# A change to a kernel

A Trainium2 kernel in raw Bass. Each change is traced through the code before it is run; then its result is given, and at the end why.

## The inputs

From the reference program:

~~~python
kernel_name = 'mk_adj_ffn_d1_adj_r2_b0a72b'
~~~

The reference program's inputs, by name, type and shape:

~~~text
x: float32 [64, 128, 256]
adj: float32 [64, 128, 128]
L0_gnn_Wv: float32 [256, 256]
L0_gnn_bv: float32 [256]
L0_gnn_aw: float32 [512, 1]
L0_gnn_ab: float32 [1]
L0_gnn_Wk: float32 [3, 256, 256]
L0_gnn_bk: float32 [3, 256]
L0_ffn_W_fc1: float32 [512, 256]
L0_ffn_b_fc1: float32 [512]
L0_ffn_W_in: float32 [2048, 512]
L0_ffn_conv_w: float32 [1024, 4]
L0_ffn_conv_b: float32 [1024]
L0_ffn_W_xproj: float32 [64, 1024]
L0_ffn_W_dt: float32 [1024, 32]
L0_ffn_b_dt: float32 [1024]
L0_ffn_A_log: float32 [1024, 16]
L0_ffn_D: float32 [1024]
L0_ffn_W_out: float32 [512, 1024]
L0_ffn_W_fc2: float32 [256, 512]
L0_ffn_b_fc2: float32 [256]
~~~

## The kernel

This version passes the check below. Parts that the changes do not touch are left out, as marked.

~~~python
from contextlib import ExitStack
import concourse.bass as bass
from concourse import mybir
F32 = mybir.dt.float32
ALU = mybir.AluOpType
ACT = mybir.ActivationFunctionType
BATCH, L, DIM = 64, 128, 256
P = 128
INNER = 1024
STATE = 16
RANK = 32
TAPS = 4
HID = 512
HOPS = 3
PAIR = 2
GROUPS = BATCH // PAIR
T = PAIR * L
KC = DIM // P
HC = HID // P
J = INNER // P
PROJ = RANK + 2 * STATE
SU = 4
Q = STATE // SU
U = J * Q
SLOTS = 4
EPS_LN = 1e-5
EPS_ROW = 1e-12
EARLY = (27, 29)
LATE = (2, 5, 9, 13, 17, 21)
Z_STEPS = (2, 3, 5, 7, 11, 13, 14, 15)
ACT_LEAD, POOL_LAG, PE_LAG = 2, 0, 1
def build(nc, x, adjT, w_inT, w_fc1, w_out, w_fc2T, w_vT, aw, bv, ab, wk, bk, b_fc1, conv_w, conv_b,
          w_xT, w_dtT, b_dt, a_log, skip, b_fc2, ident_in, out):
    bc_dram = nc.dram_tensor("bc_dram", [2, 2, STATE * T], F32).ap()
    x1_dram = nc.dram_tensor("x1_dram", [GROUPS, P, PAIR * DIM], F32).ap()
    with ExitStack() as ctx:
        def sb(name, shape):
            return ctx.enter_context(nc.sbuf_tensor(name, shape, F32))
        def sem(name):
            return ctx.enter_context(nc.semaphore(name))
        wxz = sb("wxz", [P, KC, 2 * INNER])
        wo = sb("wo", [P, J, DIM])
        wx = sb("wx", [P, J, PROJ])
        rows = sb("rows", [P, INNER])
        wks = sb("wks", [P, HOPS, KC, DIM])
        wi_rep = sb("wi_rep", [P, KC, P])
        wj_rep = sb("wj_rep", [P, KC, P])
        ident = sb("ident", [P, P])
        decay = sb("decay", [P, J, STATE])
        bxz = sb("bxz", [P, 2 * J])
        chan = sb("chan", [P, TAPS + 3, J])
        c0 = sb("c0", [P, 1])
        one_col = sb("one_col", [P, 1])
        halfs = sb("halfs", [P, PAIR])
        ones3 = rows[32:32 + HOPS, PAIR * DIM:PAIR * DIM + P]
        one1 = rows[64:65, PAIR * DIM:PAIR * DIM + P]
        wdt = rows[0:RANK, :]
        bk_row = rows[32:32 + HOPS, 0:PAIR * DIM]
        bo_row = rows[64:65, 0:PAIR * DIM]
        bc = sb("bc", [P, 2, 2, STATE, T])
        delta = sb("delta", [P, 2, J, T])
# ... lines 62 to 66 left out
        st = sb("st", [P, SLOTS, SU, T])
        upad = sb("upad", [P, 2, PAIR, L + TAPS - 1])
        yv = sb("yv", [P, 2, T])
        dbc = sb("dbc", [PROJ, T])
# ... lines 71 to 85 left out
        def bank(name, shape):
            return ctx.enter_context(nc.psum_tensor(name, shape, F32))
        y_ps = bank("y_ps", [P, 2, 512])
        u_ps = bank("u_ps", [P, 2, T])
        z_ps = bank("z_ps", [P, 4, T])
        o_ps = bank("o_ps", [P, PAIR, DIM])
        g0 = bank("g0", [P, 512])
        g1 = bank("g1", [P, 512])
# ... lines 94 to 97 left out
        def staged(*dims):
            n = 1
            for d in dims:
                n *= d
            v = stage[:, at[0]:at[0] + n]
            at[0] += n
            return v
        s_winT = staged(HC, 2 * INNER).rearrange("p (c e) -> p c e", c=HC)
        s_fc1 = staged(HC, DIM).rearrange("p (c e) -> p c e", c=HC)
        s_wout = staged(HC, INNER).rearrange("p (c e) -> p c e", c=HC)
        s_fc2T = staged(HC, DIM).rearrange("p (c e) -> p c e", c=HC)
        s_wvT = staged(KC, DIM).rearrange("p (c e) -> p c e", c=KC)
        s_awrep = staged(2 * KC, P).rearrange("p (c e) -> p c e", c=2 * KC)
        s_aw = staged(2 * KC)
        s_bv = staged(KC)
        s_bvrep = staged(KC, P).rearrange("p (c e) -> p c e", c=KC)
        s_bfc1 = staged(HC)
        s_ab = staged(1)
        s_alog = staged(J * STATE).rearrange("p (j s) -> p j s", j=J)
        names = """stands w_loaded memsets reps_made prep_mm prep_ev decay_exp decay_neg
        x_loaded adj_loaded stats aggr veps_made rstd_made normed transposed xT_made xnT_made
        e_mm e_biased e_leaky e_exp alpha_made u1_mm rowsum_eps rinv_made x1k_made u1T_mm u1T_made u2T_mm u2T_made
        h0_mm h_mm h0_made h_summed x1_made x1_stored x1_reloaded
        u_mm z_mm u_biased taps silu_u silu_z proj_mm dbc_made bc_stored b_loaded c_loaded
        dt_mm abs_relu soft_exp soft_ln delta_made du_made
        decays injected scanned c_times summed y_skip y_gated out_mm finished out_stored"""
        S = {n: sem(n) for n in names.split()}
        def wait(eng, name, value):
            if isinstance(value, int) and value <= 0:
                return
            eng.wait_ge(S[name], value)
        def stand(eng):
            eng.sem_inc(S["stands"], 1)
        def walk(eng, body, tail):
            body(eng, -2, 0, False, False, True)
            body(eng, -1, 1, False, True, True)
            body(eng, 0, 0, True, True, True)
            with eng.Fori(0, (GROUPS - 4) // 2) as i:
                body(eng, i * 2 + 1, 1, True, True, True)
                body(eng, i * 2 + 2, 0, True, True, True)
            body(eng, GROUPS - 3, 1, True, True, True)
            body(eng, GROUPS - 2, 0, True, True, False)
            body(eng, GROUPS - 1, 1, True, False, False)
            tail(eng, GROUPS, 0)
        def has_previous(k):
            return not (isinstance(k, int) and k <= 0)
        block = ctx.enter_context(nc.Block())
        @block.sync
        def _(sp):
            loads = [
                (s_wvT, w_vT), (s_aw, aw), (s_bv, bv), (s_ab[64:65, :], ab), (s_bfc1, b_fc1),
                (ident[:, :], ident_in), (wks[:, :, :, :], wk),
                (rows[32:32 + HOPS, 0:DIM], bk), (rows[32:32 + HOPS, DIM:2 * DIM], bk),
                (s_winT, w_inT), (s_fc1, w_fc1), (s_alog, a_log),
                (chan[:, 0:TAPS, :], conv_w), (chan[:, TAPS, :], conv_b), (chan[:, TAPS + 1, :], b_dt),
                (chan[:, TAPS + 2, :], skip),
                (wx[:, :, :], w_xT), (wdt, w_dtT), (s_wout, w_out), (s_fc2T, w_fc2T),
                (rows[64:65, 0:DIM], b_fc2), (rows[64:65, DIM:2 * DIM], b_fc2),
            ]
            for dst, src in loads:
                sp.dma_start(dst, src).then_inc(S["w_loaded"], 16)
            def body(sp, k, p, scan, dense, graph):
                g = k + 2
                if graph:
                    wait(sp, "x1_stored", 16 * g)
                    stand(sp)
                    wait(sp, "normed", 2 * g)
                    stand(sp)
                    sp.dma_start(xg[:, :, :], x[bass.ds(g * PAIR, PAIR)].rearrange("b t d -> t b d")
                                 if not isinstance(g, int) else
                                 x[g * PAIR:(g + 1) * PAIR].rearrange("b t d -> t b d")).then_inc(S["x_loaded"], 16)
                    wait(sp, "alpha_made", g)
                    stand(sp)
                    sp.dma_start(adjt[:, :, :], adjT[bass.ds(g * PAIR, PAIR)].rearrange("b j i -> j b i")
                                 if not isinstance(g, int) else
                                 adjT[g * PAIR:(g + 1) * PAIR].rearrange("b j i -> j b i")).then_inc(S["adj_loaded"], 16)
                if has_previous(k) and scan:
                    store_out(sp, k - 1)
                if scan:
                    wait(sp, "out_stored", 16 * k)
                    stand(sp)
                    sp.dma_start(last_x[:, :, :].rearrange("p b d -> p (b d)"),
                                 x1_dram[bass.ds(k, 1)].rearrange("a p n -> (a p) n")
                                 if not isinstance(k, int) else x1_dram[k]).then_inc(S["x1_reloaded"], 16)
                if dense:
                    g = k + 1
                    r = 1 - p
                    wait(sp, "dbc_made", g + 1)
                    stand(sp)
                    wait(sp, "b_loaded", 16 * g)
                    stand(sp)
                    sp.dma_start(bc_dram[r].rearrange("a (s t) -> (a s) t", s=STATE),
                                 dbc[RANK:PROJ, :]).then_inc(S["bc_stored"], 16)
                    wait(sp, "bc_stored", 16 * g + 16)
                    stand(sp)
                    wait(sp, "injected", U * (g - 1))
                    stand(sp)
                    sp.dma_start(bc[:, r, 0, :, :].rearrange("p s t -> p (s t)"),
                                 bc_dram[r, 0:1].to_broadcast([P, STATE * T])).then_inc(S["b_loaded"], 16)
                    wait(sp, "c_times", U * (g - 1))
                    stand(sp)
                    sp.dma_start(bc[:, r, 1, :, :].rearrange("p s t -> p (s t)"),
                                 bc_dram[r, 1:2].to_broadcast([P, STATE * T])).then_inc(S["c_loaded"], 16)
                if graph:
                    g = k + 2
                    wait(sp, "x1_made", g + 1)
                    stand(sp)
                    sp.dma_start(x1_dram[bass.ds(g, 1)].rearrange("a p n -> (a p) n")
                                 if not isinstance(g, int) else x1_dram[g],
                                 xg[:, :, :].rearrange("p b d -> p (b d)")).then_inc(S["x1_stored"], 16)
            def store_out(sp, g):
                wait(sp, "finished", g + 1)
                stand(sp)
                sp.dma_start(out[bass.ds(g * PAIR, PAIR)].rearrange("b t d -> t b d")
                             if not isinstance(g, int) else
                             out[g * PAIR:(g + 1) * PAIR].rearrange("b t d -> t b d"),
                             last_x[:, :, :]).then_inc(S["out_stored"], 16)
            def tail(sp, k, p):
                store_out(sp, k - 1)
                sp.wait_ge(S["out_stored"], 16 * GROUPS)
                sp.wait_ge(S["x1_stored"], 16 * GROUPS)
                sp.wait_ge(S["bc_stored"], 16 * GROUPS)
            walk(sp, body, tail)
        WLOADS = 22
        @block.gpsimd
        def _(pool):
            def body(pool, k, p, scan, dense, graph):
                r = 1 - p
                gd, gn = k + 1, k + 2
                for v in range(U):
                    if graph and v in (2, 26):
                        n = 2 * gn + (v == 26)
                        wait(pool, "aggr", n + 1)
                        stand(pool)
                        nc.gpsimd.tensor_scalar(veps[:, :], mv[:, :, 1], EPS_LN, None, ALU.add)\
                            .then_inc(S["veps_made"], 1)
                        wait(pool, "veps_made", n + 1)
                        nc.gpsimd.tensor_tensor(rstd[:, :], veps[:, :], halfs[:, :], ALU.pow)\
                            .then_inc(S["rstd_made"], 1)
                    if scan:
                        gate(pool, k, p, v)
                        if v >= POOL_LAG:
                            c_product(pool, k, p, v - POOL_LAG)
                        elif has_previous(k):
                            c_product(pool, k - 1, r, v + U - POOL_LAG)
                    if dense and v in EARLY:
                        step_size(pool, gd, r, EARLY.index(v))
                    if v in LATE and scan:
                        step_size(pool, k, p, len(EARLY) + LATE.index(v))
            def step_size(pool, g, r, j):
                if j == 0:
                    wait(pool, "soft_ln", g + 1)
                nc.gpsimd.tensor_tensor(delta[:, r, j, :], delta[:, r, j, :], du[:, r, j, :], ALU.add)\
                    .then_inc(S["delta_made"], 1)
                wait(pool, "delta_made", J * g + j + 1)
                nc.gpsimd.tensor_tensor(du[:, r, j, :], delta[:, r, j, :], u[:, r, j, :], ALU.mult)\
                    .then_inc(S["du_made"], 1)
            def gate(pool, k, p, v):
                if v % Q != 3:
                    return
                j = v // Q - 1
                if j < 0:
                    if not has_previous(k):
                        return
                    k, p, j = k - 1, 1 - p, J - 1
                wait(pool, "y_skip", J * k + j + 1)
                nc.gpsimd.tensor_tensor(zs[:, p, j, :], zs[:, p, j, :], yv[:, j % 2, :], ALU.mult)\
                    .then_inc(S["y_gated"], 1)
            def c_product(pool, k, p, v):
                if v == 0:
                    wait(pool, "c_loaded", 16 * k + 16)
                wait(pool, "scanned", U * k + v + 1)
                sl, q = v % SLOTS, v % Q
                nc.gpsimd.tensor_tensor(st[:, sl, :, :], st[:, sl, :, :], bc[:, p, 1, SU * q:SU * q + SU, :],
                                        ALU.mult).then_inc(S["c_times"], 1)
            def tail(pool, k, p):
                for v in range(POOL_LAG):
                    c_product(pool, k - 1, 1 - p, v + U - POOL_LAG)
                gate(pool, k, p, 3)
            walk(pool, body, tail)
        @block.scalar
        def _(act):
            act.wait_ge(S["w_loaded"], 16 * WLOADS)
            nc.scalar.activation(decay[:, :, :], s_alog, ACT.Exp).then_inc(S["decay_exp"], 1)
            act.wait_ge(S["prep_mm"], 1)
            nc.scalar.activation(wj_rep[:, :, :], g0[:, 0:KC * P].rearrange("p (c e) -> p c e", c=KC), ACT.Copy)
            nc.scalar.activation(wi_rep[:, :, :], g0[:, KC * P:2 * KC * P].rearrange("p (c e) -> p c e", c=KC),
                                 ACT.Copy)
            nc.scalar.activation(c0[:, :], g1[:, 0:1], ACT.Copy)
            nc.scalar.activation(bxz[:, :], g1[:, 16:16 + 2 * J], ACT.Copy).then_inc(S["prep_ev"], 1)
            n = 0
            for c in range(KC):
                for e in range(2 * INNER // 512):
                    act.wait_ge(S["prep_mm"], 2 + n)
                    nc.scalar.activation(wxz[:, c, 512 * e:512 * e + 512], (g0, g1)[n % 2][:, :], ACT.Copy)\
                        .then_inc(S["prep_ev"], 1)
                    n += 1
            for j in range(J):
                act.wait_ge(S["prep_mm"], 2 + n)
                nc.scalar.activation(wo[:, j, :], (g0, g1)[n % 2][:, 0:DIM], ACT.Copy).then_inc(S["prep_ev"], 1)
                n += 1
            def decays(act, k, p, v):
                j, q, sl = v // Q, v % Q, v % SLOTS
                if v == 0 and isinstance(k, int) and k == 0:
                    act.wait_ge(S["decay_neg"], 1)
                if q == 0:
                    wait(act, "delta_made", J * k + j + 1)
                wait(act, "scanned", U * k + v + 1 - SLOTS)
                for s in range(SU):
                    a = nc.scalar.activation(
                        dec[:, sl, s, :].rearrange("p (b t) -> p b t", b=PAIR)[:, :, 1:],
                        delta[:, p, j, :].rearrange("p (b t) -> p b t", b=PAIR)[:, :, 1:],
                        ACT.Exp, scale=decay[:, j, SU * q + s:SU * q + s + 1])
                a.then_inc(S["decays"], 1)
            def body(act, k, p, scan, dense, graph):
                r = 1 - p
                if scan:
                    for v in range(ACT_LEAD):
                        decays(act, k, p, v)
                for v in range(U):
                    if scan and v + ACT_LEAD < U:
                        decays(act, k, p, v + ACT_LEAD)
                    if dense:
                        dense_act(act, k + 1, r, v)
                    if graph:
                        graph_act(act, k + 2, p, v)
            def silu_half(act, g, r, h):
                b = slice(4 * h, 4 * h + 4)
                wait(act, "taps", TAPS * (J * g + 4 * h + 4))
                nc.scalar.activation(u[:, r, b, :], u[:, r, b, :], ACT.Silu).then_inc(S["silu_u"], 1)
                wait(act, "z_mm", J * g + 4 * h + 4)
                wait(act, "out_mm", J * (g - 1))
                for j in range(4 * h, 4 * h + 4):
                    a = nc.scalar.activation(zs[:, r, j, :], z_ps[:, j % 4, :], ACT.Silu,
                                             bias=bxz[:, J + j:J + j + 1])
                a.then_inc(S["silu_z"], 1)
            def dense_act(act, g, r, v):
                if v % 2 == 1 and v < 2 * J:
                    j = v // 2
                    wait(act, "u_mm", J // 2 * g + j // 2 + 1)
                    wait(act, "taps", TAPS * (J * g + j - 1))
                    nc.scalar.activation(upad[:, j % 2, :, TAPS - 1:],
                                         u_ps[:, j % 2, :].rearrange("p (b t) -> p b t", b=PAIR),
                                         ACT.Identity, bias=bxz[:, j:j + 1]).then_inc(S["u_biased"], 1)
                if v == 10:
                    silu_half(act, g, r, 0)
                if v == 18:
                    silu_half(act, g, r, 1)
                if v == 20:
                    wait(act, "proj_mm", g + 1)
                    wait(act, "bc_stored", 16 * g)
                    nc.scalar.activation(dbc[:, :], x_ps, ACT.Copy).then_inc(S["dbc_made"], 1)
                if 22 <= v < 22 + J // 2:
                    for j in range(2 * (v - 22), 2 * (v - 22) + 2):
                        wait(act, "dt_mm", J // 2 * g + j // 2 + 1)
                        if j == 0:
                            wait(act, "injected", U * (g - 1))
                        bias = chan[:, TAPS + 1, j:j + 1]
                        nc.scalar.activation(delta[:, r, j, :], d_ps[:, j % 4, :], ACT.Abs, bias=bias)
                        nc.scalar.activation(du[:, r, j, :], d_ps[:, j % 4, :], ACT.Relu, bias=bias)\
                            .then_inc(S["abs_relu"], 1)
                if v == 26:
                    wait(act, "abs_relu", J * g + J)
                    nc.scalar.activation(delta[:, r, :, :], delta[:, r, :, :], ACT.Exp, scale=-1.0)\
                        .then_inc(S["soft_exp"], 1)
                    wait(act, "soft_exp", g + 1)
                    nc.scalar.activation(delta[:, r, :, :], delta[:, r, :, :], ACT.Ln, bias=1.0)\
                        .then_inc(S["soft_ln"], 1)
            def graph_act(act, g, p, v):
                if v == 5:
                    wait(act, "transposed", 2 * g + 1)
                    nc.scalar.activation(xT[:, :, :].rearrange("p c t -> p (c t)"), g0[:, :], ACT.Copy)\
                        .then_inc(S["xT_made"], 1)
                if v == 7:
                    wait(act, "e_mm", g + 1)
                    nc.scalar.activation(att[:, :, :].rearrange("p b i -> p (b i)"), g0[:, 0:PAIR * L],
                                         ACT.Identity, bias=c0[:, 0:1]).then_inc(S["e_biased"], 1)
                if v == 9:
                    wait(act, "e_leaky", g + 1)
                    nc.scalar.activation(att[:, :, :], att[:, :, :], ACT.Exp).then_inc(S["e_exp"], 1)
                if v == 13:
                    wait(act, "rinv_made", g + 1)
                    for b in range(PAIR):
                        a = nc.scalar.activation(x1k[:, b, :], g0[:, b * DIM:(b + 1) * DIM], ACT.Copy,
                                                 scale=rinv[:, b:b + 1])
                    a.then_inc(S["x1k_made"], 1)
                if v == 14:
                    wait(act, "u1T_mm", g + 1)
                    nc.scalar.activation(u1T[:, :, :].rearrange("p c t -> p (c t)"), g1[:, :], ACT.Copy)\
                        .then_inc(S["u1T_made"], 1)
                if v == 16:
                    wait(act, "u2T_mm", g + 1)
                    nc.scalar.activation(u2T.rearrange("p c t -> p (c t)"), g0[:, :], ACT.Copy)\
                        .then_inc(S["u2T_made"], 1)
                if v == 21:
                    wait(act, "h0_mm", g + 1)
                    nc.scalar.activation(x1k[:, :, :].rearrange("p b d -> p (b d)"), g1[:, :], ACT.Copy)\
                        .then_inc(S["h0_made"], 1)
                if v == 29:
                    wait(act, "transposed", 2 * g + 2)
                    wait(act, "z_mm", J * (g - 1))
                    nc.scalar.activation(xnT[:, p, :, :].rearrange("p c t -> p (c t)"), g1[:, :], ACT.Copy)\
                        .then_inc(S["xnT_made"], 1)
            walk(act, body, lambda act, k, p: None)
        @block.tensor
        def _(pe):
            pe.wait_ge(S["w_loaded"], 16 * WLOADS)
            pe.wait_ge(S["reps_made"], 2)
            pe.wait_ge(S["memsets"], 2)
            for half in range(2):
                for c in range(KC):
                    for m in range(KC):
                        nc.tensor.matmul(g0[:, (half * KC + c) * P:(half * KC + c + 1) * P],
                                         s_wvT[:, m, c * P:(c + 1) * P], s_awrep[:, half * KC + m, :],
                                         start=(m == 0), stop=(m == KC - 1))
            for h in range(2 * KC):
                nc.tensor.matmul(g1[:, 0:1], s_bvrep[:, h % KC, :], s_aw[:, h:h + 1],
                                 start=(h == 0), stop=False)
            nc.tensor.matmul(g1[:, 0:1], one1, s_ab[64:65, :], start=False, stop=True)
            for j in range(2 * J):
                for m in range(HC):
                    mm = nc.tensor.matmul(g1[:, 16 + j:17 + j], s_winT[:, m, j * P:(j + 1) * P], s_bfc1[:, m:m + 1],
                                          start=(m == 0), stop=(m == HC - 1))
            mm.then_inc(S["prep_mm"], 1)
            n = 0
            for c in range(KC):
                for e in range(2 * INNER // 512):
                    pe.wait_ge(S["prep_ev"], max(1, n))
                    for m in range(HC):
                        mm = nc.tensor.matmul((g0, g1)[n % 2][:, :], s_fc1[:, m, c * P:(c + 1) * P],
                                              s_winT[:, m, 512 * e:512 * e + 512],
                                              start=(m == 0), stop=(m == HC - 1))
                    mm.then_inc(S["prep_mm"], 1)
                    n += 1
            for j in range(J):
                pe.wait_ge(S["prep_ev"], n)
                for m in range(HC):
                    mm = nc.tensor.matmul((g0, g1)[n % 2][:, 0:DIM], s_wout[:, m, j * P:(j + 1) * P],
                                          s_fc2T[:, m, :], start=(m == 0), stop=(m == HC - 1))
                mm.then_inc(S["prep_mm"], 1)
                n += 1
            pe.wait_ge(S["prep_ev"], n + 1)
            def body(pe, k, p, scan, dense, graph):
                r = 1 - p
                for v in range(U):
                    if dense:
                        dense_pe(pe, k + 1, r, v)
                    if graph:
                        graph_pe(pe, k + 2, p, v)
                    if scan:
                        project_out(pe, k, p, v)
                        if v >= PE_LAG:
                            state_sum(pe, k, p, v - PE_LAG)
                        elif has_previous(k):
                            state_sum(pe, k - 1, r, v + U - PE_LAG)
            def state_sum(pe, k, p, v):
                j, q, sl = v // Q, v % Q, v % SLOTS
                wait(pe, "c_times", U * k + v + 1)
                if q == 0:
                    wait(pe, "y_skip", J * k + j - 1)
                for s in range(SU):
                    mm = nc.tensor.matmul(y_ps[:, j % 2, 0:T], ident[:, :], st[:, sl, s, :],
                                          start=(q == 0 and s == 0), stop=(q == Q - 1 and s == SU - 1))
                mm.then_inc(S["summed"], 1)
            def project_out(pe, k, p, v):
                if v % Q != 1:
                    return
                j = v // Q - 2
                if j < 0:
                    if not has_previous(k):
                        return
                    k, p, j = k - 1, 1 - p, j + J
                if j == 0:
                    wait(pe, "finished", k)
                    nc.tensor.matmul(o_ps[:, :, :].rearrange("p b d -> p (b d)"), one1, bo_row,
                                     start=True, stop=False, skip_group_check=True)
                wait(pe, "y_gated", J * k + j + 1)
                for b in range(PAIR):
                    mm = nc.tensor.matmul(o_ps[:, b, :], zs[:, p, j, b * L:(b + 1) * L], wo[:, j, :],
                                          start=False, stop=(j == J - 1), skip_group_check=True)
                mm.then_inc(S["out_mm"], 1)
            def dense_pe(pe, g, r, v):
                if v % 4 == 0 and v < 2 * J:
                    wait(pe, "xnT_made", g + 1)
                    wait(pe, "u_biased", J * g + v // 2)
                    if v == 0:
                        wait(pe, "dbc_made", g)
                    for j in (v // 2, v // 2 + 1):
                        for c in range(KC):
                            mm = nc.tensor.matmul(u_ps[:, j % 2, :], wxz[:, c, j * P:(j + 1) * P],
                                                  xnT[:, r, c, :], start=(c == 0), stop=(c == KC - 1))
                    mm.then_inc(S["u_mm"], 1)
                if v in Z_STEPS:
                    j = Z_STEPS.index(v)
                    if j == 0:
                        wait(pe, "abs_relu", J * g)
                    wait(pe, "silu_z", 2 * g + j // 4)
                    for c in range(KC):
                        mm = nc.tensor.matmul(z_ps[:, j % 4, :], wxz[:, c, INNER + j * P:INNER + (j + 1) * P],
                                              xnT[:, r, c, :], start=(c == 0), stop=(c == KC - 1))
                    mm.then_inc(S["z_mm"], 1)
                if v in (17, 19):
                    h = int(v == 19)
                    wait(pe, "silu_u", 2 * g + h + 1)
                    if h == 0:
                        wait(pe, "u_biased", J * g + J)
                    for j in range(4 * h, 4 * h + 4):
                        mm = nc.tensor.matmul(x_ps, wx[:, j, :], u[:, r, j, :], start=(j == 0), stop=(j == J - 1))
                    if h == 1:
                        mm.then_inc(S["proj_mm"], 1)
                if 21 <= v < 21 + J // 2:
                    m = v - 21
                    wait(pe, "dbc_made", g + 1)
                    if m == 0:
                        wait(pe, "silu_z", 2 * g + 2)
                    if m >= 2:
                        wait(pe, "abs_relu", J * g + 2 * m - 2)
                    for j in (2 * m, 2 * m + 1):
                        mm = nc.tensor.matmul(d_ps[:, j % 4, :], wdt[:, j * P:(j + 1) * P], dbc[0:RANK, :],
                                              start=True, stop=True)
                    mm.then_inc(S["dt_mm"], 1)
# ... lines 519 to 585 left out
            def tail(pe, k, p):
                for v in range(Q + 2):
                    project_out(pe, k, p, v)
                    if v < PE_LAG:
                        state_sum(pe, k - 1, 1 - p, v + U - PE_LAG)
            walk(pe, body, tail)
        @block.vector
        def _(dve):
            nc.vector.memset(one_col[:, :], 1.0)
            nc.vector.memset(ones3, 1.0)
            nc.vector.memset(one1, 1.0)
            nc.vector.memset(halfs[:, :], -0.5).then_inc(S["memsets"], 1)
            nc.vector.memset(dec[:, :, :, :], 0.0)
            nc.vector.memset(upad[:, :, :, :], 0.0).then_inc(S["memsets"], 1)
            dve.wait_ge(S["w_loaded"], 16 * WLOADS)
            nc.vector.tensor_copy(s_awrep, s_aw[:, :, None].to_broadcast([P, 2 * KC, P])).then_inc(S["reps_made"], 1)
            nc.vector.tensor_copy(s_bvrep, s_bv[:, :, None].to_broadcast([P, KC, P])).then_inc(S["reps_made"], 1)
            dve.wait_ge(S["decay_exp"], 1)
            nc.vector.tensor_scalar(decay[:, :, :], decay[:, :, :], -1.0, None, ALU.mult).then_inc(S["decay_neg"], 1)
            def inject(dve, k, p, v):
                j, q, sl = v // Q, v % Q, v % SLOTS
                if v == 0:
                    wait(dve, "b_loaded", 16 * k + 16)
                if q == 0:
                    wait(dve, "du_made", J * k + j + 1)
                wait(dve, "summed", U * k + v + 1 - SLOTS)
                nc.vector.tensor_tensor(st[:, sl, :, :], du[:, p, j, None, :].to_broadcast([P, SU, T]),
                                        bc[:, p, 0, SU * q:SU * q + SU, :], ALU.mult).then_inc(S["injected"], 1)
            def scan_unit(dve, k, p, v):
                sl = v % SLOTS
                wait(dve, "decays", U * k + v + 1)
                wait(dve, "injected", U * k + v + 1)
                flat = st[:, sl, :, :].rearrange("p s t -> p (s t)")
                nc.vector.tensor_tensor_scan(flat, dec[:, sl, :, :].rearrange("p s t -> p (s t)"), flat, 0.0,
                                             ALU.mult, ALU.add).then_inc(S["scanned"], 1)
            def skip_term(dve, k, p, v):
                if v % Q != 2:
                    return
                j = v // Q - 1
                if j < 0:
                    if not has_previous(k):
                        return
                    k, p, j = k - 1, 1 - p, J - 1
                wait(dve, "summed", U * k + Q * (j + 1))
                wait(dve, "y_gated", J * k + j - 1)
                nc.vector.scalar_tensor_tensor(yv[:, j % 2, :], u[:, p, j, :], chan[:, TAPS + 2, j:j + 1],
                                               y_ps[:, j % 2, 0:T], ALU.mult, ALU.add).then_inc(S["y_skip"], 1)
            def finish(dve, k):
                wait(dve, "out_mm", J * k + J)
                wait(dve, "x1_reloaded", 16 * k + 16)
                nc.vector.tensor_tensor(last_x[:, :, :], o_ps[:, :, :], last_x[:, :, :], ALU.add)\
                    .then_inc(S["finished"], 1)
            def tap(dve, g, r, v, second):
                if not 2 <= v < 2 * J + 2:
                    return
                j = v // 2 - 1
                m = 2 * (v % 2) + second
                n = TAPS * (J * g + j) + m
                dst = u[:, r, j, :].rearrange("p (b t) -> p b t", b=PAIR)
                src = upad[:, j % 2, :, m:m + L]
                if m == 0:
                    wait(dve, "u_biased", J * g + j + 1)
                    nc.vector.tensor_scalar(dst, src, chan[:, 0, j:j + 1], chan[:, TAPS, j:j + 1],
                                            ALU.mult, ALU.add).then_inc(S["taps"], 1)
                else:
                    wait(dve, "taps", n)
                    nc.vector.scalar_tensor_tensor(dst, src, chan[:, m, j:j + 1], dst, ALU.mult, ALU.add)\
                        .then_inc(S["taps"], 1)
            def graph_dve(dve, g, v, late):
                if (v, late) in ((1, 0), (25, 0)):
                    second = v == 25
                    if second:
                        wait(dve, "x1_made", g + 1)
                    else:
                        wait(dve, "x_loaded", 16 * g + 16)
                    for b in range(PAIR):
                        a = nc.vector.bn_stats(bstat[:, b, :], xg[:, b, :])
                    a.then_inc(S["stats"], 1)
                if (v, late) in ((1, 1), (25, 1)):
                    second = v == 25
                    wait(dve, "stats", 2 * g + 1 + second)
                    stand(dve)
                    for b in range(PAIR):
                        a = nc.vector.bn_aggr(mv[:, b, :], bstat[:, b, :])
                    a.then_inc(S["aggr"], 1)
                if (v, late) in ((3, 0), (27, 0)):
                    second = v == 27
                    wait(dve, "rstd_made", 2 * g + 1 + second)
                    if second:
                        wait(dve, "h_mm", g + 1)
                    else:
                        wait(dve, "transposed", 2 * g)
                    for b in range(PAIR):
                        a = nc.vector.tensor_scalar(xn[:, b, :], xg[:, b, :], mv[:, b, 0:1], rstd[:, b:b + 1],
                                                    ALU.subtract, ALU.mult)
                    a.then_inc(S["normed"], 1)
                if (v, late) == (8, 0):
                    wait(dve, "e_biased", g + 1)
                    nc.vector.scalar_tensor_tensor(att[:, :, :], att[:, :, :], 0.2, att[:, :, :],
                                                   ALU.mult, ALU.max).then_inc(S["e_leaky"], 1)
                if (v, late) == (10, 0):
                    wait(dve, "e_exp", g + 1)
                    wait(dve, "adj_loaded", 16 * g + 16)
                    nc.vector.tensor_tensor(att[:, :, :], att[:, :, :], adjt[:, :, :], ALU.mult)\
                        .then_inc(S["alpha_made"], 1)
                if (v, late) == (12, 0):
                    wait(dve, "u1_mm", g + 1)
                    nc.vector.tensor_scalar(rowsum[:, :], g1[:, 0:PAIR], EPS_ROW, None, ALU.add)\
                        .then_inc(S["rowsum_eps"], 1)
                    wait(dve, "rowsum_eps", g + 1)
                    nc.vector.reciprocal(rinv[:, :], rowsum[:, :]).then_inc(S["rinv_made"], 1)
                if (v, late) == (24, 0):
                    wait(dve, "h0_made", g + 1)
                    wait(dve, "h_mm", g + 1)
                    for b in range(PAIR):
                        a = nc.vector.scalar_tensor_tensor(x1k[:, b, :], g0[:, b * DIM:(b + 1) * DIM],
                                                           rinv[:, b:b + 1], x1k[:, b, :], ALU.mult, ALU.add)
                    a.then_inc(S["h_summed"], 1)
                if (v, late) == (24, 1):
                    wait(dve, "h_summed", g + 1)
                    nc.vector.scalar_tensor_tensor(xg[:, :, :], x1k[:, :, :], 0.0, xg[:, :, :],
                                                   ALU.max, ALU.add).then_inc(S["x1_made"], 1)
            def body(dve, k, p, scan, dense, graph):
                r = 1 - p
                if scan:
                    inject(dve, k, p, 0)
                for v in range(U):
                    if dense:
                        tap(dve, k + 1, r, v, 0)
                    if scan and v + 1 < U:
                        inject(dve, k, p, v + 1)
                    if dense:
                        tap(dve, k + 1, r, v, 1)
                    if graph:
                        graph_dve(dve, k + 2, v, 0)
                    if scan:
                        scan_unit(dve, k, p, v)
                        skip_term(dve, k, p, v)
                        if v == 7 and has_previous(k):
                            finish(dve, k - 1)
                    if graph:
                        graph_dve(dve, k + 2, v, 1)
            def tail(dve, k, p):
                skip_term(dve, k, p, 2)
                finish(dve, k - 1)
            walk(dve, body, tail)
def kernel(**inputs):
# ... lines 733 to 736 left out
    def chunks(w):
        return w.reshape(w.shape[0] // P, P, *w.shape[1:]).swapaxes(0, 1)
# ... lines 739 to 753 left out
    for name, v in ins.items():
        v = np.ascontiguousarray(v)
        arrays[name + "_dram"] = v
        args[name] = nc.dram_tensor(name + "_dram", v.shape, mybir.dt.from_np(v.dtype), kind="ExternalInput").ap()
    out = nc.dram_tensor("out_dram", (BATCH, L, DIM), F32, kind="ExternalOutput").ap()
# ... lines 759 to 762 left out
~~~

## The check

Each version is built for the chip and then run in the instruction-level simulator with its race detector on. The run must end, and the outputs must be finite and agree with the reference within bounds. A version can fail by a data race, a semaphore race, a deadlock, NaN or inf, wrong values, a read of memory that it has not written, or a refusal by the build. The simulator fills memory that was never written with NaN and refuses most reads of bytes that still belong to an earlier tile.

## Change 1, to the kernel above

~~~diff
--- before.py
+++ after.py
@@ -49,6 +49,7 @@
         decay = sb("decay", [P, J, STATE])
         bxz = sb("bxz", [P, 2 * J])
         chan = sb("chan", [P, TAPS + 3, J])
+        bconv = sb("bconv", [P, J])
         c0 = sb("c0", [P, 1])
         one_col = sb("one_col", [P, 1])
         halfs = sb("halfs", [P, PAIR])
@@ -114,7 +115,7 @@
         s_bfc1 = staged(HC)
         s_ab = staged(1)
         s_alog = staged(J * STATE).rearrange("p (j s) -> p j s", j=J)
-        names = """stands w_loaded memsets reps_made prep_mm prep_ev decay_exp decay_neg
+        names = """stands w_graph w_dense memsets reps_made attn_mm attn_made fold_mm folded bconv_made decay_exp decay_neg
         x_loaded adj_loaded stats aggr veps_made rstd_made normed transposed xT_made xnT_made
         e_mm e_biased e_leaky e_exp alpha_made u1_mm rowsum_eps rinv_made x1k_made u1T_mm u1T_made u2T_mm u2T_made
         h0_mm h_mm h0_made h_summed x1_made x1_stored x1_reloaded
@@ -142,20 +143,21 @@
         def has_previous(k):
             return not (isinstance(k, int) and k <= 0)
         block = ctx.enter_context(nc.Block())
+        GRAPH_LOADS = [
+            (s_wvT, w_vT), (s_aw, aw), (s_bv, bv), (s_ab[64:65, :], ab), (ident[:, :], ident_in),
+            (wks[:, :, :, :], wk), (rows[32:32 + HOPS, 0:DIM], bk), (rows[32:32 + HOPS, DIM:2 * DIM], bk),
+        ]
+        DENSE_LOADS = [
+            (s_fc1, w_fc1), (s_winT, w_inT), (s_bfc1, b_fc1), (s_alog, a_log),
+            (chan[:, 0:TAPS, :], conv_w), (chan[:, TAPS, :], conv_b), (chan[:, TAPS + 1, :], b_dt),
+            (chan[:, TAPS + 2, :], skip), (wx[:, :, :], w_xT), (wdt, w_dtT), (s_wout, w_out), (s_fc2T, w_fc2T),
+            (rows[64:65, 0:DIM], b_fc2), (rows[64:65, DIM:2 * DIM], b_fc2),
+        ]
+        FOLDS = KC * (2 * INNER // 512)
         @block.sync
         def _(sp):
-            loads = [
-                (s_wvT, w_vT), (s_aw, aw), (s_bv, bv), (s_ab[64:65, :], ab), (s_bfc1, b_fc1),
-                (ident[:, :], ident_in), (wks[:, :, :, :], wk),
-                (rows[32:32 + HOPS, 0:DIM], bk), (rows[32:32 + HOPS, DIM:2 * DIM], bk),
-                (s_winT, w_inT), (s_fc1, w_fc1), (s_alog, a_log),
-                (chan[:, 0:TAPS, :], conv_w), (chan[:, TAPS, :], conv_b), (chan[:, TAPS + 1, :], b_dt),
-                (chan[:, TAPS + 2, :], skip),
-                (wx[:, :, :], w_xT), (wdt, w_dtT), (s_wout, w_out), (s_fc2T, w_fc2T),
-                (rows[64:65, 0:DIM], b_fc2), (rows[64:65, DIM:2 * DIM], b_fc2),
-            ]
-            for dst, src in loads:
-                sp.dma_start(dst, src).then_inc(S["w_loaded"], 16)
+            for dst, src in GRAPH_LOADS:
+                sp.dma_start(dst, src).then_inc(S["w_graph"], 16)
             def body(sp, k, p, scan, dense, graph):
                 g = k + 2
                 if graph:
@@ -218,7 +220,6 @@
                 sp.wait_ge(S["x1_stored"], 16 * GROUPS)
                 sp.wait_ge(S["bc_stored"], 16 * GROUPS)
             walk(sp, body, tail)
-        WLOADS = 22
         @block.gpsimd
         def _(pool):
             def body(pool, k, p, scan, dense, graph):
@@ -277,25 +278,29 @@
             walk(pool, body, tail)
         @block.scalar
         def _(act):
-            act.wait_ge(S["w_loaded"], 16 * WLOADS)
-            nc.scalar.activation(decay[:, :, :], s_alog, ACT.Exp).then_inc(S["decay_exp"], 1)
-            act.wait_ge(S["prep_mm"], 1)
+            for dst, src in DENSE_LOADS:
+                act.dma_start(dst, src).then_inc(S["w_dense"], 16)
+            act.wait_ge(S["attn_mm"], 1)
             nc.scalar.activation(wj_rep[:, :, :], g0[:, 0:KC * P].rearrange("p (c e) -> p c e", c=KC), ACT.Copy)
             nc.scalar.activation(wi_rep[:, :, :], g0[:, KC * P:2 * KC * P].rearrange("p (c e) -> p c e", c=KC),
                                  ACT.Copy)
-            nc.scalar.activation(c0[:, :], g1[:, 0:1], ACT.Copy)
-            nc.scalar.activation(bxz[:, :], g1[:, 16:16 + 2 * J], ACT.Copy).then_inc(S["prep_ev"], 1)
-            n = 0
-            for c in range(KC):
-                for e in range(2 * INNER // 512):
-                    act.wait_ge(S["prep_mm"], 2 + n)
-                    nc.scalar.activation(wxz[:, c, 512 * e:512 * e + 512], (g0, g1)[n % 2][:, :], ACT.Copy)\
-                        .then_inc(S["prep_ev"], 1)
-                    n += 1
-            for j in range(J):
-                act.wait_ge(S["prep_mm"], 2 + n)
-                nc.scalar.activation(wo[:, j, :], (g0, g1)[n % 2][:, 0:DIM], ACT.Copy).then_inc(S["prep_ev"], 1)
-                n += 1
+            nc.scalar.activation(c0[:, :], g1[:, 0:1], ACT.Copy).then_inc(S["attn_made"], 1)
+            def fold_out(act, v, first):
+                if v == 1 and first:
+                    act.wait_ge(S["w_dense"], 16 * len(DENSE_LOADS))
+                    nc.scalar.activation(decay[:, :, :], s_alog, ACT.Exp).then_inc(S["decay_exp"], 1)
+                    act.wait_ge(S["fold_mm"], 1)
+                    nc.scalar.activation(bxz[:, :], y_ps[:, 0, 0:2 * J], ACT.Copy).then_inc(S["folded"], 1)
+                n = v - 2 if first else FOLDS + v
+                if not (0 <= n < FOLDS if first else n < FOLDS + J):
+                    return
+                act.wait_ge(S["fold_mm"], n + 2)
+                if n < FOLDS:
+                    c, e = n // (FOLDS // KC), n % (FOLDS // KC)
+                    a = nc.scalar.activation(wxz[:, c, 512 * e:512 * e + 512], y_ps[:, n % 2, :], ACT.Copy)
+                else:
+                    a = nc.scalar.activation(wo[:, n - FOLDS, :], y_ps[:, n % 2, 0:DIM], ACT.Copy)
+                a.then_inc(S["folded"], 1)
             def decays(act, k, p, v):
                 j, q, sl = v // Q, v % Q, v % SLOTS
                 if v == 0 and isinstance(k, int) and k == 0:
@@ -319,11 +324,13 @@
                         decays(act, k, p, v + ACT_LEAD)
                     if dense:
                         dense_act(act, k + 1, r, v)
+                    if not scan:
+                        fold_out(act, v, not dense)
                     if graph:
                         graph_act(act, k + 2, p, v)
             def silu_half(act, g, r, h):
                 b = slice(4 * h, 4 * h + 4)
-                wait(act, "taps", TAPS * (J * g + 4 * h + 4))
+                wait(act, "taps", (TAPS - 1) * (J * g + 4 * h + 4))
                 nc.scalar.activation(u[:, r, b, :], u[:, r, b, :], ACT.Silu).then_inc(S["silu_u"], 1)
                 wait(act, "z_mm", J * g + 4 * h + 4)
                 wait(act, "out_mm", J * (g - 1))
@@ -335,10 +342,16 @@
                 if v % 2 == 1 and v < 2 * J:
                     j = v // 2
                     wait(act, "u_mm", J // 2 * g + j // 2 + 1)
-                    wait(act, "taps", TAPS * (J * g + j - 1))
+                    wait(act, "taps", (TAPS - 1) * (J * g + j - 1))
                     nc.scalar.activation(upad[:, j % 2, :, TAPS - 1:],
                                          u_ps[:, j % 2, :].rearrange("p (b t) -> p b t", b=PAIR),
-                                         ACT.Identity, bias=bxz[:, j:j + 1]).then_inc(S["u_biased"], 1)
+                                         ACT.Identity, bias=bxz[:, j:j + 1])
+                    if j == 0:
+                        wait(act, "y_skip", J * (g - 1))
+                        if isinstance(g, int) and g == 0:
+                            act.wait_ge(S["bconv_made"], 2)
+                    nc.scalar.activation(u[:, r, j, :], u_ps[:, j % 2, :], ACT.Identity, bias=bconv[:, j:j + 1],
+                                         scale=chan[:, TAPS - 1, j:j + 1]).then_inc(S["u_biased"], 1)
                 if v == 10:
                     silu_half(act, g, r, 0)
                 if v == 18:
@@ -401,7 +414,7 @@
             walk(act, body, lambda act, k, p: None)
         @block.tensor
         def _(pe):
-            pe.wait_ge(S["w_loaded"], 16 * WLOADS)
+            pe.wait_ge(S["w_graph"], 16 * len(GRAPH_LOADS))
             pe.wait_ge(S["reps_made"], 2)
             pe.wait_ge(S["memsets"], 2)
             for half in range(2):
@@ -413,35 +426,38 @@
             for h in range(2 * KC):
                 nc.tensor.matmul(g1[:, 0:1], s_bvrep[:, h % KC, :], s_aw[:, h:h + 1],
                                  start=(h == 0), stop=False)
-            nc.tensor.matmul(g1[:, 0:1], one1, s_ab[64:65, :], start=False, stop=True)
-            for j in range(2 * J):
+            nc.tensor.matmul(g1[:, 0:1], one1, s_ab[64:65, :], start=False, stop=True).then_inc(S["attn_mm"], 1)
+            pe.wait_ge(S["attn_made"], 1)
+            def fold(pe, v, first):
+                if v == 1 and first:
+                    pe.wait_ge(S["w_dense"], 16 * len(DENSE_LOADS))
+                    for j in range(2 * J):
+                        for m in range(HC):
+                            mm = nc.tensor.matmul(y_ps[:, 0, j:j + 1], s_winT[:, m, j * P:(j + 1) * P],
+                                                  s_bfc1[:, m:m + 1], start=(m == 0), stop=(m == HC - 1))
+                    mm.then_inc(S["fold_mm"], 1)
+                n = v - 2 if first else FOLDS + v
+                if not (0 <= n < FOLDS if first else n < FOLDS + J):
+                    return
+                pe.wait_ge(S["folded"], max(1, n))
                 for m in range(HC):
-                    mm = nc.tensor.matmul(g1[:, 16 + j:17 + j], s_winT[:, m, j * P:(j + 1) * P], s_bfc1[:, m:m + 1],
-                                          start=(m == 0), stop=(m == HC - 1))
-            mm.then_inc(S["prep_mm"], 1)
-            n = 0
-            for c in range(KC):
-                for e in range(2 * INNER // 512):
-                    pe.wait_ge(S["prep_ev"], max(1, n))
-                    for m in range(HC):
-                        mm = nc.tensor.matmul((g0, g1)[n % 2][:, :], s_fc1[:, m, c * P:(c + 1) * P],
+                    if n < FOLDS:
+                        c, e = n // (FOLDS // KC), n % (FOLDS // KC)
+                        mm = nc.tensor.matmul(y_ps[:, n % 2, :], s_fc1[:, m, c * P:(c + 1) * P],
                                               s_winT[:, m, 512 * e:512 * e + 512],
                                               start=(m == 0), stop=(m == HC - 1))
-                    mm.then_inc(S["prep_mm"], 1)
-                    n += 1
-            for j in range(J):
-                pe.wait_ge(S["prep_ev"], n)
-                for m in range(HC):
-                    mm = nc.tensor.matmul((g0, g1)[n % 2][:, 0:DIM], s_wout[:, m, j * P:(j + 1) * P],
-                                          s_fc2T[:, m, :], start=(m == 0), stop=(m == HC - 1))
-                mm.then_inc(S["prep_mm"], 1)
-                n += 1
-            pe.wait_ge(S["prep_ev"], n + 1)
+                    else:
+                        j = n - FOLDS
+                        mm = nc.tensor.matmul(y_ps[:, n % 2, 0:DIM], s_wout[:, m, j * P:(j + 1) * P],
+                                              s_fc2T[:, m, :], start=(m == 0), stop=(m == HC - 1))
+                mm.then_inc(S["fold_mm"], 1)
             def body(pe, k, p, scan, dense, graph):
                 r = 1 - p
                 for v in range(U):
                     if dense:
                         dense_pe(pe, k + 1, r, v)
+                    if not scan:
+                        fold(pe, v, not dense)
                     if graph:
                         graph_pe(pe, k + 2, p, v)
                     if scan:
@@ -455,6 +471,8 @@
                 wait(pe, "c_times", U * k + v + 1)
                 if q == 0:
                     wait(pe, "y_skip", J * k + j - 1)
+                    if isinstance(k, int) and k == 0 and j == 0:
+                        pe.wait_ge(S["folded"], 1 + FOLDS + J)
                 for s in range(SU):
                     mm = nc.tensor.matmul(y_ps[:, j % 2, 0:T], ident[:, :], st[:, sl, s, :],
                                           start=(q == 0 and s == 0), stop=(q == Q - 1 and s == SU - 1))
@@ -482,6 +500,8 @@
                     wait(pe, "u_biased", J * g + v // 2)
                     if v == 0:
                         wait(pe, "dbc_made", g)
+                        if isinstance(g, int) and g == 0:
+                            pe.wait_ge(S["folded"], 1 + FOLDS)
                     for j in (v // 2, v // 2 + 1):
                         for c in range(KC):
                             mm = nc.tensor.matmul(u_ps[:, j % 2, :], wxz[:, c, j * P:(j + 1) * P],
@@ -597,11 +617,9 @@
             nc.vector.memset(halfs[:, :], -0.5).then_inc(S["memsets"], 1)
             nc.vector.memset(dec[:, :, :, :], 0.0)
             nc.vector.memset(upad[:, :, :, :], 0.0).then_inc(S["memsets"], 1)
-            dve.wait_ge(S["w_loaded"], 16 * WLOADS)
+            dve.wait_ge(S["w_graph"], 16 * len(GRAPH_LOADS))
             nc.vector.tensor_copy(s_awrep, s_aw[:, :, None].to_broadcast([P, 2 * KC, P])).then_inc(S["reps_made"], 1)
             nc.vector.tensor_copy(s_bvrep, s_bv[:, :, None].to_broadcast([P, KC, P])).then_inc(S["reps_made"], 1)
-            dve.wait_ge(S["decay_exp"], 1)
-            nc.vector.tensor_scalar(decay[:, :, :], decay[:, :, :], -1.0, None, ALU.mult).then_inc(S["decay_neg"], 1)
             def inject(dve, k, p, v):
                 j, q, sl = v // Q, v % Q, v % SLOTS
                 if v == 0:
@@ -640,17 +658,16 @@
                     return
                 j = v // 2 - 1
                 m = 2 * (v % 2) + second
-                n = TAPS * (J * g + j) + m
+                n = (TAPS - 1) * (J * g + j) + m
+                if m == TAPS - 1:
+                    return
                 dst = u[:, r, j, :].rearrange("p (b t) -> p b t", b=PAIR)
-                src = upad[:, j % 2, :, m:m + L]
                 if m == 0:
                     wait(dve, "u_biased", J * g + j + 1)
-                    nc.vector.tensor_scalar(dst, src, chan[:, 0, j:j + 1], chan[:, TAPS, j:j + 1],
-                                            ALU.mult, ALU.add).then_inc(S["taps"], 1)
                 else:
                     wait(dve, "taps", n)
-                    nc.vector.scalar_tensor_tensor(dst, src, chan[:, m, j:j + 1], dst, ALU.mult, ALU.add)\
-                        .then_inc(S["taps"], 1)
+                nc.vector.scalar_tensor_tensor(dst, upad[:, j % 2, :, m:m + L], chan[:, m, j:j + 1], dst,
+                                               ALU.mult, ALU.add).then_inc(S["taps"], 1)
             def graph_dve(dve, g, v, late):
                 if (v, late) in ((1, 0), (25, 0)):
                     second = v == 25
@@ -707,6 +724,16 @@
                                                    ALU.max, ALU.add).then_inc(S["x1_made"], 1)
             def body(dve, k, p, scan, dense, graph):
                 r = 1 - p
+                if dense and not scan:
+                    dve.wait_ge(S["decay_exp"], 1)
+                    nc.vector.tensor_scalar(decay[:, :, :], decay[:, :, :], -1.0, None, ALU.mult)\
+                        .then_inc(S["decay_neg"], 1)
+                    dve.wait_ge(S["folded"], 1)
+                    nc.vector.tensor_tensor(bconv[:, :], bxz[:, 0:J], chan[:, TAPS - 1, :], ALU.mult)\
+                        .then_inc(S["bconv_made"], 1)
+                    dve.wait_ge(S["bconv_made"], 1)
+                    nc.vector.tensor_tensor(bconv[:, :], bconv[:, :], chan[:, TAPS, :], ALU.add)\
+                        .then_inc(S["bconv_made"], 1)
                 if scan:
                     inject(dve, k, p, 0)
                 for v in range(U):
~~~

### Trace

1. Hunks in order.
 - New SBUF tile `bconv` [P, J], 32 bytes per partition.
 - `w_loaded`, `prep_mm` and `prep_ev` are replaced by `w_graph`, `w_dense`, `attn_mm`, `attn_made`, `fold_mm`, `folded` and `bconv_made`.
 - The 22 loads become 8 on SP (`w_graph`) and 14 on ACT (`w_dense`).
 - ACT prologue: only `wj_rep`, `wi_rep` and `c0` stay. `fold_out` evacuates `bxz`, `wxz` and `wo` from `y_ps`. `decay` exp moves inside it.
 - ACT `dense_act`: a second activation writes `u[:, r, j, :]`; there is a new wait on `y_skip`, and `taps` counts use TAPS - 1.
 - PE: `fold` into `y_ps` banks 0 and 1, with `folded` waits before `state_sum` and the first u matmul.
 - DVE: `tap` has three steps accumulating onto `u`; `decay_neg` and `bconv` are computed at the start of body k = -1.

2. Loads. `16 * len(GRAPH_LOADS)` is 128 and `16 * len(DENSE_LOADS)` is 224; 8 + 14 = 22 matches the removed WLOADS. Every wait is for the full total of its stream, which the Trainium skill's DMA page requires, since only the full increment says that all data landed. `chan` is in the dense list. Its DVE readers come after `dve.wait_ge(S["decay_exp"], 1)`, which ACT issues after its 224 wait. PE reads `wx`, `wdt` and `bo_row` after its own 224 wait at v = 1 of k = -2. These close.

3. Fold banks. In k = -2, PE at v = 1 writes `y_ps[:, 0, 0:16]` and makes fold_mm 1. ACT copies `bxz`, making folded 1. At v = 2, n = 0 goes to bank 0 and waits folded 1. At v = 3, n = 1 goes to bank 1. At v = 4, n = 2 goes to bank 0 and waits folded 2, which is the copy of n = 0. In general n waits for folded n, and the copy of n - 2 makes exactly n. ACT waits `fold_mm` n + 2, which matmul n makes. Last: n = 15 in bank 1 at k = -1, v = 7, waits 15; its copy makes 17. `state_sum` at k = 0, j = 0 waits 1 + 8 + 8 = 17. No bank is shared by PE and ACT at once.

4. Could the fold deadlock in k = -2 or -1? The u matmul of g = 0 waits folded 9, made by the ACT copy of n = 7 at v = 9 of k = -2. Fold n = 8 at k = -1, v = 0 waits 8, also from k = -2. ACT at v = 1 waits `u_mm` 1, which PE issues at v = 0. `bconv_made` 2 needs decay_exp and folded 1, both from k = -2. No cycle shows; `graph_pe` is left out, so its steps cannot be placed.

5. Staging lifetime. The binding of `stage` is left out. The staged total is 8192 + 1024 + 4096 + 1024 + 512 + 512 + 4 + 2 + 256 + 4 + 1 + 128 = 15755 floats, and `bc` holds 16384, so it may lie there. If so, `s_winT` at 0..8191 meets the `bc[:, 0]` loads of g = 0. Those wait `dbc_made` 1, behind u matmuls that waited folded 9, after the last read of `s_winT`. `s_wout` and `s_fc2T` at 9216..14335 meet `bc[:, 1]` of g = 1, which waits `dbc_made` 2; PE issues the projection behind it after fold 15. That placement closes.

6. Convolution arithmetic. The last tap's term was chan3 * (u_ps + bxz), and the first tap added conv_b; together chan3 * (u_ps + bxz) + conv_b. The new activation gives scale * u_ps + bconv with bconv = bxz * chan3 + conv_b, the same value. DVE adds m = 0, 1, 2. Counts: n = 3 * (J * g + j) + m. ACT reuses `upad[:, j % 2]` after 3 * (J * g + j - 1), which is every tap through j - 2. For g = 0, j = 2 this is 3, the three taps of j = 0. `silu_half` waits 12 and 24 for g = 0. The `u_biased` increment sits on the second activation, and ACT is strict FIFO. Values are sound.

7. The new write to `u` ahead of DVE. Is the previous use of buffer r finished? ACT waits `wait(act, "y_skip", J * (g - 1))` at j = 0. Group g - 2 has its last skip at count J * (g - 1), so the data are protected. Who makes that count, and when?
 - `skip_term` acts at v % 4 == 2 with j = v // 4 - 1. In body k, v = 6 gives j = 0, v = 10 gives j = 1, and v = 30 gives j = 6. j = 7 comes at v = 2 of body k + 1.
 - After DVE body k = 0, `y_skip` is at most 7.

8. Trips by k. For k = -1, g = 0: the value is -8, no wait. For k = 0, g = 1: the value is 0, no wait. The first trip of the Fori is k = 1, g = 2: ACT at v = 1 waits `y_skip` 8.
 - Count 8 is DVE's `skip_term` at k = 1, v = 2, with j < 0 turned into k = 0, j = 7.
 - DVE's order within v = 2 is `tap(dve, k + 1, r, v, 0)`, `inject`, `tap(..., 1)`, `graph_dve`, `scan_unit`, and only then `skip_term`.
 - `tap` at v = 2: j = 2 // 2 - 1 = 0, m = 0, so it runs `wait(dve, "u_biased", J * g + j + 1)` = 17.
 - `u_biased` after g = 0 and g = 1 is 16. Number 17 is incremented by the activation on `u[:, r, 0, :]`, which stands after the `y_skip` 8 wait in ACT's stream.

 ACT waits for y_skip 8, DVE must first pass u_biased 17, and ACT supplies 17 only past its wait. This is a two-engine cycle.

9. Can another increment break it? `y_skip` is incremented only in `skip_term`, on DVE, and `u_biased` only in `dense_act`. The first activation into `upad` carries no increment after the change; in the earlier code it carried `u_biased` and needed no `y_skip`, so DVE could pass the tap. Each engine's stream runs its waits in order, so DVE cannot skip the tap. The cycle does not depend on timing.

10. Does anything fail before k = 1? Bodies -2, -1 and 0 were followed: fold banks, loads, bconv and the folded gates hold. In k = 0 ACT writes `u` buffer 1 for the first time while `skip_term` reads buffer 0. `bconv` is written by DVE before its first read through `bconv_made` 2. Its operands are SBUF fp32, legal for DVE and ACT, and the activation's [P, 1] scale and bias are of the form ScalarE takes. Nothing earlier is found in the printed lines.

11. Weighing: the cycle at k = 1 is certain on every schedule. The unseen staging alias and `graph_pe` leave only a small chance of an earlier failure. The forecast is a hang: ACT on `y_skip` 8 and DVE on `u_biased` 17, with PE, Pool and SP stopping behind them.

Verdict before the run: it deadlocks (chance of passing: 2 in 100).

### Result

The version deadlocked.

~~~text
DeadlockException: Deadlock detected!
simulate(): machine quiescent with 26 timeline(s) still parked — deadlock:
  Core 0: DVE waits for ACT, ACT waits for DVE.
  The program has branches, so an instruction said to be still to come may never run.
  Core 0: DVE is stuck at I-5945 (TensorScalarPtr, kernel.py:669): u_biased (Sem144) is 16 and must be >= 17. ACT I
~~~

## Trying a fix

Step 8 found it: the message's DVE wait, u_biased at 16 and needing 17, is its tap wait; ACT's half is cut off. The repair tried here issues `skip_term` before that tap, keeping ACT's `y_skip` wait.

~~~diff
--- before.py
+++ after.py
@@ -738,4 +738,6 @@
                     inject(dve, k, p, 0)
                 for v in range(U):
+                    if scan:
+                        skip_term(dve, k, p, v)
                     if dense:
                         tap(dve, k + 1, r, v, 0)
@@ -748,5 +750,4 @@
                     if scan:
                         scan_unit(dve, k, p, v)
-                        skip_term(dve, k, p, v)
                         if v == 7 and has_previous(k):
                             finish(dve, k - 1)
~~~

DVE at v = 2 now makes `y_skip` 8k before asking for `u_biased` 8g + 1. The moved skip needs the same `summed` count that `inject` of v + 1 needs in that step, and a `y_gated` count that Pool makes several steps earlier. Scans 0 and 1 need only decays issued ahead of ACT's wait. Bank and `yv` guards keep their counts. The left-out `graph_pe` and faults first reached in the loop remain small risks. Chance of passing: 91 in 100.

The patched version passed the check.

The pass confirms that no wait cycle remains and the values hold; no chip run was made. The patch cures the fault and keeps all of the change. It gives up a little freedom: at each v % Q == 2 that has a tap (v = 2, 6, 10 and 14) the first tap now also stands behind `summed` and `y_gated` when a skip is made there. By the counts, moving just the v = 2 call would do (not run). The whole group's count at j = 0 is more than that write needs: channel j of group g - 2 has its skip read at count J * (g - 2) + j + 1, so a wait for that count ahead of each write would also break the cycle. In the forecast, "need only decays" omits `wait(dve, "injected", U * k + v + 1)`, which DVE itself meets.

## Why change 1 failed

The deciding rule comes from the code: each engine runs its waits in program order, and neither count has another producer. Before the change, DVE itself made the first write to `u` and the skip read, and its own waits in between, such as the one on `injected`, covered the read with no wait between engines. A chip would hang on the same unsatisfiable waits, which the hangs page of the Trainium skill names as a usual cause (not run).

The trace in hindsight. The forecast was right, by the right cause. Step 8 decided it, with step 7 placing the eighth `y_skip` in body k = 1, v = 2 and step 9 ruling out other increments. Step 5 rested on a guess at where `stage` lies, and step 4 left `graph_pe` open. The patched version keeps the fold order, the step counts of the taps and the load split, so its pass settles those doubts for the simulator.

To carry over. When an engine's write is moved ahead behind a new wait for the old reader, find the loop position where the awaited count is made, and check that the producing engine needs, before it, nothing that the waiter issues only after its wait. In a rotated pipeline, a whole-group count may come only in the next body. Then either the producer moves ahead of whatever depends on the waiter, or the waiter asks only for the smaller count that its write needs, or it waits later.
